# Four-layer transformer with linear and softmax attention and mixture-of-experts feed-forwards

A Trainium2 kernel in raw Bass, and a series of changes to it. Each change is traced through the code, then its result is given.

The kernel keeps sixteen batches of 128 tokens in the SBUF tensor `K.x` and runs a linear attention, three softmax-attention layers each with a feed-forward stage, and a fourth attention with a feed-forward over dequantised weights. `pipeline` drives the attention stages on every engine: a few static steps, a hardware loop over pairs of steps, and a static tail, with different steps of one batch spread over neighbouring bodies. `groups` drives the feed-forward stages over four groups of four batches. PE writes matmuls and transposes to PSUM banks, ACT and DVE evacuate them, GpSimd builds blocked operands, and SP and ACT issue the loads. Named semaphores order the engines, and `Chain` makes DVE wait for its own earlier writes.

## The kernel

This version passes the check below. Parts that the changes do not touch are left out, as marked.

~~~python
from contextlib import ExitStack
from types import SimpleNamespace
import concourse.bass as bass
from concourse import mybir
F32 = mybir.dt.float32
BF16 = mybir.dt.bfloat16
I32 = mybir.dt.int32
U8 = mybir.dt.uint8
ALU = mybir.AluOpType
ACT = mybir.ActivationFunctionType
AX = mybir.AxisListType
B, T, D = 16, 128, 128
H, HD = 16, 8
G = 4
NG = H // G
HD3 = 64
E = 8
GB = 4
NT = GB * T
LN_EXP = "natural_log_exp_and_others"
NEG = -1.5 * 2.0 ** 127
EPS = 1e-5
COLS = ["ln1_s", "ln1_b", "ln2_s", "ln2_b", "bq1", "bk1", "bq2", "bk2", "qn_w", "qn_b", "kn_w", "kn_b"]
ROWS = [("bq0", D), ("bk0", D), ("bv0", D), ("scale0", D), ("bo", D), ("bv1", D), ("bp1", D), ("bv2", D),
        ("bout2", D), ("bu3", D), ("bg1", E), ("br2", E)]
ROW_AT = {}
# ... lines 27 to 30 left out
NROW = _at
NCOL = len(COLS)
SEMS = (
    "a_done a_ready c3_ready c_ready centre_step cols_loaded consts_loaded consts_ready deq_ready exp3_done "
    "exp_done int_loaded k3n_ready kblk_ready l3_hr_step l3_rec_step l3_res_step l3_rstd_ready "
    "l3_rstd_step l3_split_step l3_stat_step l3_var_ready l3_xn_ready lin_f_ready lin_f_step lin_kv_done "
    "lin_kv_ready lin_o_done lin_o_ready lin_o_step lin_p_done lin_p_ready lin_qT_done lin_qT_ready lin_ratio_ready "
    "lin_root_ready lin_root_step lin_rstd_ready lin_rstd_step lin_stat_step lin_var_ready lin_w_loaded lin_xT_done "
    "lin_xT_ready lin_xn_ready m33_ready m3_ready mT_done mT_ready masks_loaded oT_done oT_ready on3_done on_ready "
    "out_done part_step pc_ready prow2_ready pv3_done pv_done q3n_ready q_done qblk_ready qk_done qkv_ready rec_step "
    "res_step rh_ready rows_loaded rstd2_ready rstd2_step rstd_ready rstd_step s3_done s3_ready s_ready set_step "
    "smax_done sp_step spe_ready spl_ready split_step spu_ready spz_ready sq_ready ss_ready stat_step v_done "
    "var2_ready var2_step var_ready w3_centred w3_loaded x1_step x3_done xT_done xT_ready x_done x_loaded xn_ready "
    "y_done y_ready "
)
NGR = B // GB
FFN_COUNTS = {n: [NGR] * 4 for n in ("var_ready", "rstd_step", "rstd_ready", "stat_step", "xn_ready", "xT_ready", "xT_done")}
# ... lines 48 to 53 left out
class From:
    def __init__(self, sem, base):
        self.sem, self.base = sem, base
def wait(eng, sem, value):
    if isinstance(sem, From):
        sem, value = sem.sem, value + sem.base
    if not (isinstance(value, int) and value <= 0):
        eng.wait_ge(sem, value)
class Chain:
    def __init__(self, eng, sem, k, per):
        self.eng, self.sem, self.base, self.per, self.n = eng, sem, k * per, per, 0
        if isinstance(sem, From):
            self.sem, self.base = sem.sem, k * per + sem.base
    def link(self, ins):
        self.n += 1
        ins.then_inc(self.sem, 1)
        self.eng.wait_ge(self.sem, self.base + self.n)
    def done(self):
        assert self.n == self.per, (self.n, self.per)
# ... lines 73 to 78 left out
    def static(self):
        return isinstance(self.i, int)
    def exists(self, count=B):
        return not self.static() or 0 <= self.c < count
    def within(self, count=B):
        return min(max(self.c, 0), count) if self.static() else self.n
def pipeline(eng, body, before, after):
    first, pairs = 1, (B - before - 1) // 2
    for c in range(-before, first):
        body(Step(0, c))
    with eng.Fori(0, pairs) as i:
        body(Step(i, first))
        body(Step(i, first + 1))
    for c in range(first + 2 * pairs, B + after):
        body(Step(0, c))
def batch(t, n):
    return t[:, n, :] if isinstance(n, int) else t[:, bass.ds(n, 1), :].rearrange("p a d -> p (a d)")
def attn_pe(nc, pe, K, lay):
    Wq, Wk, Wv, Wo = K.attn_w[lay]
    k0 = B * lay
    def transpose_x(s):
        k = s.n + k0
        wait(pe, K.xn_ready, k + 1)
        wait(pe, K.xT_done, k)
        wait(pe, K.oT_done, k0 + (s + -2).within())
        nc.tensor.transpose(K.pT[:, 0:T], K.xn[:, :], K.ident[:, :]).then_inc(K.xT_ready, 1)
    def project(s):
# ... lines 106 to 111 left out
        wait(pe, K.xT_done, k + 1)
        wait(pe, K.qk_done, k)
        wait(pe, K.v_done, k)
        nc.tensor.matmul(K.pP[:, 0:T], Wq, K.xT[:, s.par, :], start=True, stop=True)
        nc.tensor.matmul(K.pP[:, T:2 * T], Wk, src, start=True, stop=True)
        nc.tensor.matmul(K.pP[:, 2 * T:3 * T], src, Wv, start=True, stop=True).then_inc(K.qkv_ready, 1)
    def row_scores(s, g):
        k = s.n + k0
# ... lines 120 to 137 left out
    def transpose_max(s):
        k = s.n + k0
        wait(pe, K.m3_ready, k + 1)
        wait(pe, K.mT_done, k)
        wait(pe, K.y_done, k0 + (s + -1).within())
        nc.tensor.transpose(K.pMb[:, 0:T], K.m3[:, :], K.identb[:, :]).then_inc(K.mT_ready, 1)
    def col_scores(s, g):
        k = s.n + k0
        if g == 0:
            wait(pe, K.mT_done, k + 1)
            wait(pe, K.qblk_ready, k + 1)
        wait(pe, K.exp_done, 4 * k + g - 1)
        bank, r = K.pC[g % 2], slice(32 * g, 32 * g + 32)
# ... lines 151 to 187 left out
    def body(s):
        a, nx, pr = s + 1, s + 2, s + -1
        for g in range(NG):
            if s.exists():
                col_scores(s, g)
            if a.exists():
                row_scores(a, g)
            if g == 0:
                if pr.exists():
                    transpose_o(pr)
                if nx.exists():
                    transpose_x(nx)
            if g == 1 and pr.exists():
                out_project(pr)
            if g >= 1 and s.exists():
                probs_v(s, g - 1)
        if nx.exists():
            project(nx)
        if s.exists():
            probs_v(s, NG - 1)
        if a.exists():
            transpose_max(a)
    pipeline(pe, body, 3, 1)
def attn_act(nc, act, K, lay):
# ... lines 212 to 224 left out
    def keep_xT(s):
        wait(act, K.xT_ready, s.n + k0 + 1)
        if lay == 0:
            op = nc.scalar.activation(K.xT[:, s.par, :], K.pT[:, 0:T], ACT.Identity, scale=K.col("ln1_s"),
# ... lines 229 to 232 left out
    def keep_qk(s):
        wait(act, K.qkv_ready, s.n + k0 + 1)
        if lay == 0:
            nc.scalar.mul(K.qT[:, s.par, :], K.pP[:, 0:T], HD ** -0.5).then_inc(K.q_done, 1)
            nc.scalar.copy(K.kT[:, s.par, :], K.pP[:, T:2 * T]).then_inc(K.qk_done, 1)
        else:
            nc.scalar.activation(K.qT[:, s.par, :], K.pP[:, 0:T], ACT.Identity, scale=HD ** -0.5,
                                 bias=K.bqs[:, lay - 1:lay]).then_inc(K.q_done, 1)
            nc.scalar.activation(K.kT[:, s.par, :], K.pP[:, T:2 * T], ACT.Identity,
                                 bias=K.col(f"bk{lay}")).then_inc(K.qk_done, 1)
    def keep_mT(s):
        wait(act, K.mT_ready, s.n + k0 + 1)
        nc.scalar.copy(K.mT[:, :], K.pMb[:, 0:T]).then_inc(K.mT_done, 1)
    def exp(s, g):
        k = s.n + k0
        wait(act, K.c_ready, 4 * k + g + 1)
        wait(act, K.pv_done, 4 * k + g - 1)
        if lay and g == 0:
            wait(act, K.pc_ready, k - B + 1)
        bias = 0.0 if lay == 0 else K.pc[:, s.par, :]
        nc.scalar.activation(K.pt[:, g % 2, :], K.pC[g % 2][:, :], ACT.Exp, bias=bias).then_inc(K.exp_done, 1)
    def keep_oT(s):
        wait(act, K.oT_ready, s.n + k0 + 1)
        nc.scalar.copy(K.oT[:, :], K.pT[:, 0:T]).then_inc(K.oT_done, 1)
    if lay:
        act.wait_ge(K.consts_ready, K.n_consts)
    def body(s):
        a, nx, pr, st = s + 1, s + 2, s + -1, s + 3
        for g in range(NG):
            if s.exists():
                exp(s, g)
            if g == 0:
                if pr.exists():
                    keep_oT(pr)
                if nx.exists():
                    keep_xT(nx)
        if nx.exists():
            keep_qk(nx)
        if a.exists():
            keep_mT(a)
        if st.exists():
            rstd(st)
    pipeline(act, body, 3, 1)
def attn_dve(nc, dve, K, lay):
    k0 = B * lay
    def stats(s):
        k = s.n + k0
        c = Chain(dve, K.stat_step, k, 1)
        c.link(nc.vector.bn_stats(K.bn[:, :], batch(K.x, s.n)))
        nc.vector.memset(K.spare[:, :], 0.0)
        nc.vector.bn_aggr(K.mv[:, s.par, :], K.bn[:, :]).then_inc(K.var_ready, 1)
        if lay == 0:
            wait(dve, K.rstd_ready, k + 1)
            c = Chain(dve, K.var2_step, s.n, 1)
            c.link(nc.vector.tensor_tensor(K.var2a[:, :], K.mv[:, s.par, 1:2], K.rs[:, s.par, 0:1], ALU.mult))
            nc.vector.tensor_tensor(K.var2[:, :], K.var2a[:, :], K.rs[:, s.par, 0:1], ALU.mult).then_inc(K.var2_ready, 1)
    def normalise(s):
        k = s.n + k0
        wait(dve, K.rstd_ready, k + 1)
        wait(dve, K.xT_ready, k)
        if lay == 0:
            nc.vector.tensor_scalar(batch(K.x1, s.n), batch(K.x, s.n), K.mv[:, s.par, 0:1], K.rs[:, s.par, 0:1],
                                    ALU.subtract, ALU.mult).then_inc(K.x1_step, 1)
            wait(dve, K.rstd2_ready, s.n + 1)
            dve.wait_ge(K.x1_step, s.n + 1)
            nc.vector.tensor_scalar(K.xn[:, :], batch(K.x1, s.n), K.rs[:, s.par, 1:2], None,
                                    ALU.mult).then_inc(K.xn_ready, 1)
        else:
            nc.vector.tensor_scalar(K.xn[:, :], batch(K.x, s.n), K.mv[:, s.par, 0:1], K.rs[:, s.par, 0:1],
                                    ALU.subtract, ALU.mult).then_inc(K.xn_ready, 1)
    def keep_v(s):
        wait(dve, K.qk_done, s.n + k0 + 1)
        src = K.pP[:, 2 * T:3 * T].rearrange("p (h d) -> p h d", h=H)
        dst = K.vaug[:, s.par, :, 0:HD]
        if lay == 0:
            op = nc.vector.tensor_copy(dst, src)
        else:
            op = nc.vector.tensor_tensor(dst, src, K.row(f"bv{lay}").rearrange("p (h d) -> p h d", h=H), ALU.add)
        op.then_inc(K.v_done, 1)
    def row_max(s, g):
        wait(dve, K.s_ready, 4 * (s.n + k0) + g + 1)
        nc.vector.reduce_max(K.m[:, G * g:G * g + G], K.pS[g % 2][:, :].rearrange("p (a k) -> p a k", a=G),
                             AX.X).then_inc(K.smax_done, 1)
# ... lines 316 to 325 left out
    def normalise_o(s):
        k = s.n + k0
        dve.wait_ge(K.pv_done, 4 * k + 4)
        po = K.pO[:, 0:H * (HD + 1)].rearrange("p (h d) -> p h d", h=H)
        c = Chain(dve, K.rec_step, k, 1)
# ... lines 331 to 334 left out
    def residual(s):
        k = s.n + k0
        wait(dve, K.y_ready, k + 1)
        bias = K.row({0: "bo", 1: "bp1", 2: "bout2"}[lay])
        nc.vector.tensor_tensor(K.yb[:, :], K.pM[:, 0:D], bias, ALU.add).then_inc(K.y_done, 1)
        dve.wait_ge(K.y_done, k + 1)
        if lay == 0:
            c = Chain(dve, K.res_step, s.n, 1)
            c.link(nc.vector.tensor_tensor(batch(K.x1, s.n), batch(K.x1, s.n), K.yb[:, :], ALU.add))
            nc.vector.tensor_tensor(batch(K.x, s.n), batch(K.x, s.n), batch(K.x1, s.n), ALU.add).then_inc(K.x_done, 1)
        else:
            nc.vector.tensor_tensor(batch(K.x, s.n), batch(K.x, s.n), K.yb[:, :], ALU.add).then_inc(K.x_done, 1)
    def body(s):
        a, nx, pr, st = s + 1, s + 2, s + -1, s + 3
        if nx.exists():
            normalise(nx)
        for g in range(NG):
            if a.exists():
                row_max(a, g)
            if g == 1 and pr.exists():
                residual(pr)
        if a.exists():
            split_max(a)
        if s.exists():
            normalise_o(s)
        if nx.exists():
            keep_v(nx)
        if st.exists():
            stats(st)
    dve.wait_ge(K.x_done, K.x_before_attn[lay])
    pipeline(dve, body, 3, 1)
def attn_pool(nc, pool, K, lay):
    k0 = B * lay
    def body(s):
        nx = s + 2
        if not nx.exists():
            return
        k = nx.n + k0
        hm = K.hmask[:, :].unsqueeze(2).to_broadcast([D, G, T])
        wait(pool, K.qk_done, k + 1)
        if lay:
            nc.gpsimd.tensor_copy(K.pc[:, nx.par, :], batch(K.pcol[lay], nx.n)).then_inc(K.pc_ready, 1)
        nc.gpsimd.tensor_tensor(K.kblk[:, nx.par, :, :], K.kT[:, nx.par, :].unsqueeze(1).to_broadcast([D, G, T]), hm,
                                ALU.mult).then_inc(K.kblk_ready, 1)
        wait(pool, K.q_done, k + 1)
        nc.gpsimd.tensor_tensor(K.qblk[:, nx.par, :, :], K.qT[:, nx.par, :].unsqueeze(1).to_broadcast([D, G, T]), hm,
                                ALU.mult).then_inc(K.qblk_ready, 1)
    pipeline(pool, body, 3, 1)
def lin_pe(nc, pe, K):
# ... lines 384 to 387 left out
    def project(s):
# ... lines 389 to 393 left out
        nc.tensor.matmul(K.pP[:, D:2 * D], c, K.lin_w[:, 1, :], start=True, stop=True)
        nc.tensor.matmul(K.pP[:, 2 * D:3 * D], c, K.lin_w[:, 2, :], start=True, stop=True).then_inc(K.lin_p_ready, 1)
    def kv(s):
        wait(pe, K.lin_f_ready, s.n + 1)
# ... lines 398 to 400 left out
        nc.tensor.matmul(K.pM[:, 0:D + 1], K.feat[:, s.par, 1, :], K.linv[:, s.par, :], start=True,
                         stop=True).then_inc(K.lin_kv_ready, 1)
    def out(s):
        wait(pe, K.lin_qT_done, s.n + 1)
        wait(pe, K.lin_kv_done, s.n + 1)
        wait(pe, K.lin_o_done, s.n)
        nc.tensor.matmul(K.pO[:, 0:D + H], K.lqT[:, :], K.kvblk[:, :], start=True, stop=True).then_inc(K.lin_o_ready, 1)
    pe.wait_ge(K.lin_w_loaded, 48)
    pe.wait_ge(K.consts_loaded, 16)
    def body(s):
        nx = s + 2
        if s.exists():
            kv(s)
        if nx.exists():
            transpose_x(nx)
        if s.exists():
            out(s)
        if nx.exists():
            project(nx)
# ... lines 420 to 437 left out
    def body(s):
        a, nx, st = s + 1, s + 2, s + 3
        if s.exists():
            keep_qT(s)
        if nx.exists():
            keep_xT(nx)
        if a.exists():
            ratio(a)
        if st.exists():
            rstd(st)
    pipeline(act, body, 3, 0)
def lin_dve(nc, dve, K):
    def stats(s):
        c = Chain(dve, K.lin_stat_step, s.n, 1)
        c.link(nc.vector.bn_stats(K.bn[:, :], batch(K.x, s.n)))
        nc.vector.memset(K.spare[:, :], 0.0)
        nc.vector.bn_aggr(K.mv[:, s.par, :], K.bn[:, :]).then_inc(K.lin_var_ready, 1)
    def normalise(s):
        wait(dve, K.lin_rstd_ready, s.n + 1)
        wait(dve, K.lin_xT_ready, s.n)
        nc.vector.tensor_scalar(K.xn[:, :], batch(K.x, s.n), K.mv[:, s.par, 0:1], K.rs[:, s.par, 0:1],
                                ALU.subtract, ALU.mult).then_inc(K.lin_xn_ready, 1)
    def features(s):
# ... lines 461 to 464 left out
        c.link(nc.vector.tensor_tensor(K.ft[:, :, :], qk, K.row2("bq0", "bk0").rearrange("p (a d) -> p a d", a=2), ALU.add))
        nc.vector.tensor_tensor(K.linv[:, s.par, 0:D], K.pP[:, 2 * D:3 * D], K.row("bv0"), ALU.add).then_inc(K.lin_p_done, 1)
        c.link(nc.vector.tensor_scalar(K.ft[:, :, :], K.ft[:, :, :], 0.0, 1e-6, ALU.max, ALU.add))
        c.link(nc.vector.tensor_tensor(K.ft[:, :, :], K.ft[:, :, :], K.isp[:, :].unsqueeze(1).to_broadcast(two), ALU.mult))
# ... lines 469 to 488 left out
    def residual(s):
# ... lines 490 to 496 left out
        dve.wait_ge(K.lin_o_done, s.n + 1)
        nc.vector.tensor_tensor(batch(K.x, s.n), batch(K.x, s.n), K.yb[:, :], ALU.add).then_inc(K.x_done, 1)
    dve.wait_ge(K.x_loaded, 16)
    def body(s):
        a, nx, st = s + 1, s + 2, s + 3
        if s.exists():
            within_heads(s)
        if nx.exists():
            normalise(nx)
        if a.exists():
            features(a)
        if s.exists():
            residual(s)
        if st.exists():
            stats(st)
    pipeline(dve, body, 3, 0)
def groups(eng, body):
    with eng.Fori(0, B // GB - 1) as i:
        body(i, True)
    body(B // GB - 1, False)
def ffn_pe(nc, pe, K, kind):
    F = K.ffn[kind]
    NE, HB = F.experts, F.blocks
    def transpose_x(g):
        wait(pe, F.xn_ready, g + 1)
# ... lines 522 to 535 left out
    def hidden(g, e):
        for hb in range(HB):
            v = e * HB + hb
            if kind in (1, 2):
                wait(pe, F.h_done, g * (NE * HB) + max(v - 3, 0))
                nc.tensor.matmul(K.pH[v % 4][:, :], F.w1[:, e, hb * T:(hb + 1) * T], K.xTg[:, :], start=True,
                                 stop=True).then_inc(F.h_ready.sem, 1)
            else:
                for q, w, free in ((0, F.w1, F.silu_done), (1, F.w2, F.h_done)):
# ... lines 545 to 572 left out
    def body(g, more):
        hidden(g, 0)
        for e in range(NE):
            if e + 1 < NE:
                hidden(g, e + 1)
            if e == 0 and kind in (1, 2):
                weights_T(g)
            if e == NE - 1 and more:
                transpose_x(g + 1)
            down(g, e)
        if kind in (1, 2):
            down_bias(g)
        if more:
            logits(g + 1)
    groups(pe, body)
def ffn_act(nc, act, K, kind):
    F = K.ffn[kind]
    NE, HB = F.experts, F.blocks
# ... lines 591 to 609 left out
    def hidden(g, e):
        for hb in range(HB):
            v = e * HB + hb
            u = g * (NE * HB) + v
            if kind in (1, 2):
# ... lines 615 to 617 left out
                nc.scalar.activation(K.hT[:, e % 2, hb, :], K.pH[v % 4][:, :], ACT.Relu,
                                     bias=F.b1[:, v:v + 1]).then_inc(F.h_done.sem, 1)
            else:
                wait(act, F.a_ready, u + 1)
# ... lines 622 to 627 left out
    def body(g, more):
        if NE > 1:
            gate_exp(g)
        for e in range(NE):
            hidden(g, e)
            if e == 1 and kind in (1, 2):
                keep_wT(g)
        if more:
            if kind in (0, 3):
                act.preload_act_table_set(LN_EXP)
            rstd(g + 1)
            keep_xT(g + 1)
# ... lines 640 to 642 left out
def ffn_dve(nc, dve, K, kind):
    F = K.ffn[kind]
    NE, HB = F.experts, F.blocks
    src = K.x1 if kind == 0 else K.x
    f4 = [T, GB, E]
    def stats(g):
        c = Chain(dve, F.stat_step, g, 1)
        for b in range(GB):
            op = nc.vector.bn_stats(K.bng[:, b, :], batch(src, g * GB + b))
        c.link(op)
        nc.vector.memset(K.spare[:, :], 0.0)
        for b in range(GB):
            op = nc.vector.bn_aggr(K.mvg[:, b, :], K.bng[:, b, :])
        op.then_inc(F.var_ready.sem, 1)
    def normalise(g):
        wait(dve, F.rstd_ready, g + 1)
        wait(dve, F.xT_ready, g)
        for b in range(GB):
            op = nc.vector.tensor_scalar(K.xg[:, b, :], batch(src, g * GB + b), K.mvg[:, b, 0:1], K.rsg[:, b:b + 1],
                                         ALU.subtract, ALU.mult)
        op.then_inc(F.xn_ready.sem, 1)
    def first_max(c, onehot):
        c.link(nc.vector.reduce_max(K.gm[:, :], K.gl[:, :, :], AX.X))
        c.link(nc.vector.tensor_tensor(onehot, K.gl[:, :, :], K.gm[:, :].unsqueeze(2).to_broadcast(f4), ALU.is_equal))
        c.link(nc.vector.tensor_tensor(onehot, onehot, K.desc[:, :].unsqueeze(1).to_broadcast(f4), ALU.mult))
        c.link(nc.vector.reduce_max(K.gi[:, :], onehot, AX.X))
        c.link(nc.vector.tensor_tensor(onehot, onehot, K.gi[:, :].unsqueeze(2).to_broadcast(f4), ALU.is_equal))
    def gating(g):
        wait(dve, F.l_ready, g + 1)
        pl = K.pP[:, 0:GB * E].rearrange("p (b e) -> p b e", b=GB)
        c = Chain(dve, F.gate_step, g, 17 if kind == 0 else 8)
        if kind == 0:
            c.link(nc.vector.tensor_copy(K.gl[:, :, :], pl))
            first_max(c, K.g1[:, :, :])
            c.link(nc.vector.tensor_copy(K.gm1[:, :], K.gm[:, :]))
            c.link(nc.vector.scalar_tensor_tensor(K.gl[:, :, :], K.g1[:, :, :], NEG, K.gl[:, :, :], ALU.mult, ALU.add))
            first_max(c, K.g2[:, :, :])
            nc.vector.tensor_tensor(K.gd[:, 0:GB], K.gm[:, :], K.gm1[:, :], ALU.subtract).then_inc(F.d_ready.sem, 1)
            wait(dve, F.e_ready, g + 1)
            c.link(nc.vector.tensor_scalar(K.gs[:, :], K.ge[:, 0:GB], 1.0, None, ALU.add))
            c.link(nc.vector.reciprocal(K.gs[:, :], K.gs[:, :]))
            c.link(nc.vector.tensor_tensor(K.g2[:, :, :], K.g2[:, :, :], K.ge[:, 0:GB].unsqueeze(2).to_broadcast(f4), ALU.mult))
# ... lines 685 to 731 left out
    def body(g, more):
        if NE > 1:
            gating(g)
        for e in range(NE):
            if kind in (0, 3):
                product(g, e)
            if e == max(NE - 2, 0) and more:
                stats(g + 1)
            if e:
                add_up(g, e - 1)
        if more:
            normalise(g + 1)
        add_up(g, NE - 1)
        if kind in (1, 2):
            add_up(g, NE)
# ... lines 747 to 749 left out
class Uses:
    ORDER = [("oT0", -1), ("oT1", -1), ("y", -1), ("xT", 2), ("Q0", 2), ("Q1", 2), ("K0", 2), ("K1", 2), ("m", 1),
             ("V0", 2), ("V1", 2), ("QT0", 2), ("QT1", 2), ("KT0", 2), ("KT1", 2)]
    def __init__(self):
        self.total, self.looped = 0, None
    def of(self, s):
        n = len(self.ORDER)
        if s.static():
            if self.looped is not None:
                self.total, self.looped = self.looped + n * 2 * ((B - 3 - 1) // 2), None
            start = self.total
        else:
            if self.looped is None:
                self.looped = self.total
            base = self.looped + n * (s.c - 1)
            start = s.i * (2 * n) + base
        names = [name for name, d in self.ORDER if (s + d).exists()]
        at = {name: start + j for j, name in enumerate(names)}
        even = self.total if s.static() else base
        self.bank = {name: (even + j) % 2 for j, name in enumerate(names)}
        if s.static():
# ... lines 771 to 773 left out
def attn3_pe(nc, pe, K):
# ... lines 775 to 790 left out
    def transpose_qk(s, which):
        wait(pe, (K.q3n_ready, K.k3n_ready)[which], s.n + 1)
        for half in range(2):
            bank = free(f"{'QK'[which]}T{half}")
# ... lines 795 to 811 left out
    def col_scores(s, u):
        if u == 0:
            wait(pe, K.a_done, uses.start - (6 if (s + 1).exists() else 0))
        wait(pe, K.exp3_done, 4 * s.n + u - 1)
        r = slice(64 * (u % 2), 64 * (u % 2) + 64)
# ... lines 817 to 850 left out
    def body(s):
        uses.of(s)
        a, nx, pr = s + 1, s + 2, s + -1
        for u in range(4):
            if s.exists():
                col_scores(s, u)
            if a.exists():
                row_scores(a, u)
            if u == 0 and pr.exists():
                transpose_o(pr)
            if u >= 1 and s.exists():
                probs_v(s, u - 1)
            if u == 1:
                if pr.exists():
                    out_project(pr)
                if nx.exists():
                    transpose_x(nx)
            if u == 2 and nx.exists():
                project(nx, 0)
                project(nx, 1)
        if s.exists():
            probs_v(s, 3)
        if a.exists():
            transpose_max(a)
        if nx.exists():
            project(nx, 2)
            transpose_qk(nx, 0)
            transpose_qk(nx, 1)
    pipeline(pe, body, 3, 1)
def attn3_act(nc, act, K):
# ... lines 881 to 895 left out
    def keep_v(s):
        for half in range(2):
            nc.scalar.copy(K.v3[:, s.par, half * 8:(half + 1) * 8, 0:HD3],
                           taken(f"V{half}")[:, :].rearrange("p (h d) -> p h d", h=8)).then_inc(K.a_done, 1)
# ... lines 900 to 904 left out
    def keep_qkT(s, which):
        dst = (K.q3T, K.k3T)[which]
        w, b = ((K.qn8[:, 0:1], K.qn8[:, 1:2]), (K.col("kn_w"), K.col("kn_b")))[which]
        for half in range(2):
            nc.scalar.activation(dst[:, s.par, half * 4:(half + 1) * 4, :].rearrange("p a q -> p (a q)"),
                                 taken(f"{'QK'[which]}T{half}")[:, :], ACT.Identity, scale=w, bias=b).then_inc(K.a_done, 1)
    def exp(s, u):
        wait(act, K.c3_ready, 4 * s.n + u + 1)
        wait(act, K.pv3_done, 4 * s.n + u - 1)
        nc.scalar.activation(K.pt[:, u % 2, :], K.pC[u % 2][:, :], ACT.Exp).then_inc(K.exp3_done, 1)
    def keep_oT(s):
        for half in range(2):
            nc.scalar.copy(K.o3T[:, half * 4:(half + 1) * 4, :].rearrange("p a q -> p (a q)"),
                           taken(f"oT{half}")[:, :]).then_inc(K.a_done, 1)
    def body(s):
        uses.of(s)
        a, nx, pr, st = s + 1, s + 2, s + -1, s + 3
        for u in range(4):
            if s.exists():
                exp(s, u)
            if u == 0 and pr.exists():
                keep_oT(pr)
            if u == 1:
                if pr.exists():
                    wait(act, K.x3_done, pr.n)
                    nc.scalar.copy(K.yb[:, :], taken("y")[:, 0:D]).then_inc(K.a_done, 1)
                if nx.exists():
                    nc.scalar.copy(K.xT[:, nx.par, :], taken("xT")[:, 0:T]).then_inc(K.a_done, 1)
            if u == 2 and nx.exists():
                keep_qk(nx, 0)
                keep_qk(nx, 1)
        if a.exists():
            nc.scalar.copy(K.mT[:, :], taken("m")[:, :].bitcast(BF16)[:, 0:T]).then_inc(K.a_done, 1)
        if nx.exists():
            keep_v(nx)
            head_rstd(nx)
            keep_qkT(nx, 0)
            keep_qkT(nx, 1)
        if st.exists():
            rstd(st)
    pipeline(act, body, 3, 1)
def attn3_dve(nc, dve, K):
    uses = Uses()
    def stats(s):
        c = Chain(dve, K.l3_stat_step, s.n, 1)
        c.link(nc.vector.bn_stats(K.bn[:, :], batch(K.x, s.n)))
        nc.vector.memset(K.spare[:, :], 0.0)
        nc.vector.bn_aggr(K.mv[:, s.par, :], K.bn[:, :]).then_inc(K.l3_var_ready, 1)
    def normalise(s):
        wait(dve, K.l3_rstd_ready, s.n + 1)
        nc.vector.tensor_scalar(K.xn[:, :], batch(K.x, s.n), K.mv[:, s.par, 0:1], K.rs[:, s.par, 0:1],
                                ALU.subtract, ALU.mult).then_inc(K.l3_xn_ready, 1)
    def row_max(s, u):
# ... lines 958 to 968 left out
    def normalise_o(s, u):
        wait(dve, K.pv3_done, 4 * s.n + u + 1)
        po = K.pO3[u % 2][:, 0:4 * (HD3 + 1)].rearrange("p (a d) -> p a d", a=4)
        out = K.on3[:, :].rearrange("p (j a b d) -> p j a b d", j=2, a=4, b=2)[:, u // 2, :, u % 2, :]
# ... lines 973 to 981 left out
    def head_norm(s, which):
        if which == 0:
            wait(dve, K.rh_ready, s.n + 1)
        op = nc.vector.tensor_tensor(K.qk3n[:, which, :].rearrange("p (h d) -> p h d", h=H),
                                     K.qk3[:, which, :].rearrange("p (h d) -> p h d", h=H),
                                     K.rh[:, which * H:(which + 1) * H].unsqueeze(2).to_broadcast([T, H, HD3]), ALU.mult)
        op.then_inc((K.q3n_ready, K.k3n_ready)[which], 1)
    def residual(s):
        wait(dve, K.a_done, uses.at["y"] + 1)
        c = Chain(dve, K.l3_res_step, s.n, 1)
        c.link(nc.vector.tensor_tensor(K.y3[:, :], K.yb[:, :], K.row("bu3"), ALU.add))
        nc.vector.tensor_tensor(batch(K.x, s.n), batch(K.x, s.n), K.y3[:, :], ALU.add).then_inc(K.x3_done, 1)
    dve.wait_ge(K.x_done, K.x_before_attn[3])
    def body(s):
        uses.of(s)
        a, nx, pr, st = s + 1, s + 2, s + -1, s + 3
        if nx.exists():
            normalise(nx)
        for u in range(4):
            if a.exists():
                row_max(a, u)
            if u >= 1 and s.exists():
                normalise_o(s, u - 1)
            if u == 2 and pr.exists():
                residual(pr)
        if a.exists():
            split_max(a)
        if s.exists():
            normalise_o(s, 3)
        if nx.exists():
            squares(nx)
            head_norm(nx, 0)
            head_norm(nx, 1)
        if st.exists():
            stats(st)
# ... lines 1017 to 1021 left out
    def body(s):
        uses.of(s)
        if (s + 2).exists():
            wait(pool, K.a_done, uses.at["K1"] + 1)
            nc.gpsimd.tensor_tensor(K.sq3[:, :, :], K.qk3[:, :, :], K.qk3[:, :, :], ALU.mult).then_inc(K.sq_ready, 1)
    pipeline(pool, body, 3, 1)
CONSTS = [("ident", T), ("blockmask", T), ("headmask", H), ("hmask", G), ("desc", E), ("selc", H), ("causal", T),
          ("causalT", T), ("row0", T)]
NCONST = sum(w for _, w in CONSTS)
CONST_AT = {}
# ... lines 1032 to 1104 left out
def before_layer3(nc, dve, K):
    for n, w in enumerate((K.w3qkv[:, 0, :], K.w3qkv[:, 1, :])):
# ... lines 1107 to 1112 left out
        nc.vector.tensor_tensor(heads, heads, K.rec[:, :].unsqueeze(2).to_broadcast([T, H, HD3]),
                                ALU.add).then_inc(K.w3_centred, 1)
        dve.wait_ge(K.w3_centred, n + 1)
    nc.vector.memset(K.v3[:, :, :, HD3:HD3 + 1], 1.0)
    dve.wait_ge(K.int_loaded, 48)
    nc.vector.tensor_scalar(K.wint[:, :], K.wint[:, :].bitcast(I32), 1.0 / 127.0, None, ALU.mult).then_inc(K.deq_ready, 1)
def build(nc, a, out):
    ctx = ExitStack()
    with ctx:
        def sb(name, shape, dt=F32):
            return ctx.enter_context(nc.sbuf_tensor(name, shape, dt))
        K = SimpleNamespace()
# ... lines 1125 to 1162 left out
        K.causalT, K.row0 = sb("causalTb", [T, T], BF16), sb("row0b", [T, T], BF16)
        K.sel = sb("sel", [T, H, T], BF16)
        K.eps, K.bqs, K.qn8 = sb("eps", [128, 1]), sb("bqs", [D, 2]), sb("qn8", [128, 2])
        prow = sb("prow", [128, B, T], BF16)
        K.prow = {1: prow, 2: prow}
        K.pcol = {1: sb("pcol1", [T, B, 1]), 2: sb("pcol2", [T, B, 1])}
        K.spare, K.pc = sb("spare", [T, 1]), sb("pc", [T, 2, 1])
        K.mcol, K.mrow = sb("mcol", [T, 2, B], U8), sb("mrow", [1, 2, B * T], U8)
        K.amf = sb("amf", [T, 2, T])
        K.amask, K.amaskT = sb("amask", [T, 3, T], BF16), sb("amaskT", [T, 3, T], BF16)
        shared = sb("shared", [128, 2 * 4 * NT])
        K.sp, K.isp = shared[:, 2048:2816].rearrange("p (a d) -> p a d", a=6), sb("isp", [128, D])
        K.ctx, K.xT = sb("ctx", [D, 2, T]), sb("xT", [D, 2, T])
# ... lines 1176 to 1197 left out
        bank = [ctx.enter_context(nc.psum_tensor(f"bank{n}", [128, 512], F32)) for n in range(8)]
# ... lines 1199 to 1201 left out
        K = SimpleNamespace(**{**vars(K), **{n: ctx.enter_context(nc.semaphore(n)) for n in SEMS.split()}})
        K.ctx_loaded = [ctx.enter_context(nc.semaphore(f"ctx_loaded{n}")) for n in range(2)]
        K.attn_w_loaded = [ctx.enter_context(nc.semaphore(f"attn_w_loaded{n}")) for n in range(3)]
        ffn_sems = {n: ctx.enter_context(nc.semaphore(f"ffn_{n}")) for n in FFN_COUNTS}
        K.ffn = {}
        for kind in range(4):
            F = SimpleNamespace(scale=1.0, w_loaded=ctx.enter_context(nc.semaphore(f"ffn_w_loaded{kind}")),
# ... lines 1209 to 1222 left out
        K.x_before_attn = {0: 16, 1: 33, 2: 50, 3: 67}
        K.x_before_ffn = {0: 32, 1: 49, 2: 66, 3: 68}
        K.n_consts = 1
        block = ctx.enter_context(nc.Block())
        @block.sync
        def _(sp):
            sp.dma_start(K.x[:, :, :], a.x).then_inc(K.x_loaded, 16)
            sp.dma_start(K.consts[:, :], a.consts).then_inc(K.consts_loaded, 16)
            sp.dma_start(K.rows[:, :], a.rows.partition_broadcast(128)).then_inc(K.rows_loaded, 16)
            sp.dma_start(K.cols[:, :], a.cols).then_inc(K.cols_loaded, 16)
            sp.dma_start(K.mcol[:, :, :].bitcast(I32), a.mcol).then_inc(K.masks_loaded, 16)
            sp.dma_start(K.mrow[:, :, :].bitcast(I32), a.mrow).then_inc(K.masks_loaded, 16)
            sp.dma_start(K.amf[:, :, :], a.amf).then_inc(K.masks_loaded, 32)
            ctxT = a.ctxT
            def load_ctx(s):
                src = ctxT[s.n] if s.static() else ctxT[bass.ds(s.n, 1)].rearrange("a d t -> d (a t)")
                sp.dma_start(K.ctx[:, s.par, :], src).then_inc(K.ctx_loaded[s.par], 16)
            def lin(s):
                if s.c >= 2 or not s.static():
                    wait(sp, K.lin_p_ready, s.n - 1)
                load_ctx(s)
            pipeline(sp, lin, 0, 0)
            for lay in (1, 2):
                def attn(s):
                    wait(sp, K.qkv_ready, s.n + B * lay - 1)
                    load_ctx(s)
                sp.wait_ge(K.lin_p_ready, B)
                pipeline(sp, attn, 0, 0)
            sp.wait_ge(K.qkv_ready, 3 * B)
            uses = Uses()
            def attn3(s):
                uses.of(s)
                if s.exists() or s.c < 0:
                    wait(sp, K.a_ready, uses.start)
                if (s + 3).exists():
                    load_ctx(s + 3)
            pipeline(sp, attn3, 3, 1)
            for g in range(B // GB):
                wait(sp, K.ffn[3].acc_done, g + 1)
                sp.dma_start(out.rearrange("b t d -> t b d")[:, g * GB:(g + 1) * GB, :],
                             K.x[:, g * GB:(g + 1) * GB, :]).then_inc(K.out_done, 16)
            sp.wait_ge(K.out_done, 16 * (B // GB))
        @block.scalar
        def _(act):
            act.dma_start(K.lin_w[:, :, :], a.lin_w).then_inc(K.lin_w_loaded, 48)
            act.dma_start(K.wsmall[0][:, :, :], a.attn_w[0]).then_inc(K.attn_w_loaded[0], 64)
            act.dma_start(gates[:, :, :], a.gates).then_inc(F0.w_loaded, 16)
            act.dma_start(w0_1, a.w0_1.rearrange("e d h -> d e h")).then_inc(F0.w_loaded, 16)
            act.dma_start(w0_2, a.w0_2.rearrange("e d h -> d e h")).then_inc(F0.w_loaded, 16)
            act.dma_start(w0_3, a.w0_3).then_inc(F0.w_loaded, 16)
            for n, F, w, w2, aw, aw2 in ((1, F1, w1_1, w1_2, a.w1_1, a.w1_2), (2, F2, w2_1, w2_2, a.w2_1, a.w2_2)):
                act.dma_start(K.wsmall[n][:, :, :], a.attn_w[n]).then_inc(K.attn_w_loaded[n], 64)
                act.dma_start(F.w1, aw.rearrange("e d h -> d e h")).then_inc(F.w_loaded, 16)
                act.dma_start(w2[:, :, :, :], aw2).then_inc(F.w_loaded, 16)
                act.dma_start(b1s[:, n - 1, :], a.b1s[n - 1]).then_inc(F.w_loaded, 16)
                act.dma_start(b2s[:, n - 1, :], a.b2s[n - 1]).then_inc(F.w_loaded, 32)
            act.dma_start(K.w3qkv[:, :, :], a.w3qkv).then_inc(K.w3_loaded, 48)
            act.dma_start(K.wu[:, :, :], a.wu).then_inc(K.w3_loaded, 16)
            act.dma_start(K.wint[:, :].bitcast(I32), a.wint).then_inc(K.int_loaded, 48)
            setup_act(nc, act, K)
            lin_act(nc, act, K)
# ... lines 1284 to 1289 left out
        def _(dve):
            setup_dve(nc, dve, K)
            lin_dve(nc, dve, K)
            for lay in range(3):
                if lay == 2:
                    before_layer2(nc, dve, K)
                attn_dve(nc, dve, K, lay)
                ffn_dve(nc, dve, K, lay)
            before_layer3(nc, dve, K)
            attn3_dve(nc, dve, K)
            ffn_dve(nc, dve, K, 3)
        @block.tensor
        def _(pe):
            lin_pe(nc, pe, K)
            for lay in range(3):
                if lay == 2:
                    pe.wait_ge(K.prow2_ready, 1)
                attn_pe(nc, pe, K, lay)
                ffn_pe(nc, pe, K, lay)
            attn3_pe(nc, pe, K)
            ffn_pe(nc, pe, K, 3)
        @block.gpsimd
        def _(pool):
            for lay in range(3):
                attn_pool(nc, pool, K, lay)
            attn3_pool(nc, pool, K)
INPUTS = ["x", "ctxT", "lin_w", "attn_w", "gates", "w0_1", "w0_2", "w0_3", "w1_1", "w1_2", "w2_1", "w2_2", "b1s", "b2s",
          "w3qkv", "wu", "wint", "rows", "cols", "consts", "mcol", "mrow", "amf"]
def constants(np):
    p, c = np.arange(128)[:, None], np.arange(128)[None, :]
    r16 = np.arange(16)[None, :]
    parts = {
        "ident": p == c, "blockmask": p // HD == c // HD, "headmask": p // HD == r16,
        "hmask": p % 32 // HD == np.arange(G)[None, :], "desc": np.zeros((128, 1)) + (E - np.arange(E)[None, :]),
        "selc": (p % H == r16) & (p < 3 * H), "causal": (c > p) * NEG, "causalT": (p > c) * NEG, "row0": (p == 0) & (c >= 0),
    }
    return np.concatenate([np.asarray(parts[n], np.float32) for n, _ in CONSTS], axis=1)
def lay_out(np, v):
    f = {n: np.ascontiguousarray(a) for n, a in v.items()}
    d = {"x": f["x"].transpose(1, 0, 2), "ctxT": f["ctx_1024"].transpose(0, 2, 1)}
    d["lin_w"] = np.stack([f[f"L0_xattn_W{n}"] for n in "qkv"], 1)
    kv = f["L1_xattn_Wkv"]
    d["attn_w"] = np.stack([
        np.stack([f["L0_ffn_wq"], f["L0_ffn_wk"], f["L0_ffn_wv"], f["L0_ffn_wo"]], 1),
        np.stack([f["L1_xattn_Wq"], kv[:, :D], kv[:, D:], f["L1_xattn_Wp"]], 1),
        np.stack([f[f"L2_xattn_W{n}"].T for n in ("q", "k", "v", "out")], 1)])
    d["gates"] = np.stack([f["L0_ffn_gate_w"], f["L1_ffn_w_gate"], f["L2_ffn_Wr"]], 1)
    d["w0_1"], d["w0_2"], d["w0_3"] = f["L0_ffn_w1"], f["L0_ffn_w2"], f["L0_ffn_w3"]
    d["w1_1"], d["w1_2"], d["w2_1"], d["w2_2"] = f["L1_ffn_W1"], f["L1_ffn_W2"], f["L2_ffn_W1"], f["L2_ffn_W2"]
    for n in ("w0_3", "w1_2", "w2_2"):
        d[n] = d[n].reshape(E, -1, 128, D).transpose(2, 0, 1, 3)
    d["b1s"] = np.stack([f[f"L{n}_ffn_b1"].reshape(E * 4, 128).T for n in (1, 2)])
    d["b2s"] = np.stack([f[f"L{n}_ffn_b2"] for n in (1, 2)])
    d["w3qkv"] = np.stack([f[f"L3_xattn_W{n}"].T for n in "qkv"], 1)
    d["wu"] = f["L3_xattn_Wu"].T.reshape(8, 128, D).transpose(1, 0, 2)
    down = f["L3_ffn_w_down"].T.reshape(3, 128, D).transpose(1, 0, 2).reshape(128, 3 * D)
    d["wint"] = np.concatenate([f["L3_ffn_w_gate"].T, f["L3_ffn_w_up"].T, down], 1)
    bkv = f["L1_xattn_bkv"]
    rows = {"bq0": "L0_xattn_bq", "bk0": "L0_xattn_bk", "bv0": "L0_xattn_bv", "scale0": "L0_xattn_scale", "bo": "L0_ffn_bo",
            "bp1": "L1_xattn_bp", "bv2": "L2_xattn_bv", "bout2": "L2_xattn_bout", "bu3": "L3_xattn_bu",
            "bg1": "L1_ffn_b_gate", "br2": "L2_ffn_br"}
    d["rows"] = np.concatenate([bkv[D:] if n == "bv1" else f[rows[n]].reshape(-1) for n, _ in ROWS])
    twice = lambda n: np.concatenate([f[n], f[n]])
    d["cols"] = np.stack([f["L0_ffn_ln1_scale"], f["L0_ffn_ln1_shift"], f["L0_ffn_ln2_scale"], f["L0_ffn_ln2_shift"],
                          f["L1_xattn_bq"], bkv[:D], f["L2_xattn_bq"], f["L2_xattn_bk"], twice("L3_xattn_qn_w"),
                          twice("L3_xattn_qn_b"), twice("L3_xattn_kn_w"), twice("L3_xattn_kn_b")], 1)
    d["consts"] = constants(np)
    m1, m2 = (f[n].view(np.uint8) for n in ("mask_BxS2_bf1", "mask_BxS2_bf0"))
    d["mcol"] = np.ascontiguousarray(np.stack([m1.T, m2.T], 1)).view(np.int32)
    d["mrow"] = np.stack([m1.reshape(-1), m2.reshape(-1)])[None].view(np.int32)
    d["amf"] = np.stack([f["mask_SxS2_ff0"], f["mask_SxS2_ff0"].T], 1)
    return {n: np.ascontiguousarray(d[n]) for n in INPUTS}
def kernel(**inputs):
    import numpy as np
    import concourse.bacc as bacc
    from concourse.bass_utils import run_bass_kernel_spmd
    nc = bacc.Bacc("TRN2", target_bir_lowering=False, num_devices=1)
    arrays = lay_out(np, inputs)
    a = SimpleNamespace(**{n: nc.dram_tensor(f"in_{n}", v.shape, mybir.dt.from_np(v.dtype), kind="ExternalInput").ap()
                           for n, v in arrays.items()})
    out = nc.dram_tensor("out_x", (B, T, D), F32, kind="ExternalOutput").ap()
    build(nc, a, out)
    r = run_bass_kernel_spmd(nc, [{f"in_{n}": v for n, v in arrays.items()}], core_ids=[0])
    return r.results[0]["out_x"]
~~~

## The check

Each version is built for the chip and then run in the instruction-level simulator with its race detector on. The run must end, and the outputs must be finite and agree with the reference within bounds. A version can fail by a data race (a PSUM bank conflict among them), a semaphore race, a deadlock, NaN or inf, wrong values, a read of memory that it has not written, or a refusal by the build. The simulator fills memory that was never written with NaN and refuses most reads of bytes that still belong to an earlier tile.

## Change 1, to the kernel above

~~~diff
--- before.py
+++ after.py
@@ -279,7 +279,7 @@
         k = s.n + k0
         c = Chain(dve, K.stat_step, k, 1)
         c.link(nc.vector.bn_stats(K.bn[:, :], batch(K.x, s.n)))
-        nc.vector.memset(K.spare[:, :], 0.0)
+        dve.wait_ge(K.x_loaded, 16)
         nc.vector.bn_aggr(K.mv[:, s.par, :], K.bn[:, :]).then_inc(K.var_ready, 1)
         if lay == 0:
             wait(dve, K.rstd_ready, k + 1)
@@ -450,7 +450,6 @@
     def stats(s):
         c = Chain(dve, K.lin_stat_step, s.n, 1)
         c.link(nc.vector.bn_stats(K.bn[:, :], batch(K.x, s.n)))
-        nc.vector.memset(K.spare[:, :], 0.0)
         nc.vector.bn_aggr(K.mv[:, s.par, :], K.bn[:, :]).then_inc(K.lin_var_ready, 1)
     def normalise(s):
         wait(dve, K.lin_rstd_ready, s.n + 1)
@@ -650,7 +649,6 @@
         for b in range(GB):
             op = nc.vector.bn_stats(K.bng[:, b, :], batch(src, g * GB + b))
         c.link(op)
-        nc.vector.memset(K.spare[:, :], 0.0)
         for b in range(GB):
             op = nc.vector.bn_aggr(K.mvg[:, b, :], K.bng[:, b, :])
         op.then_inc(F.var_ready.sem, 1)
@@ -948,7 +946,7 @@
     def stats(s):
         c = Chain(dve, K.l3_stat_step, s.n, 1)
         c.link(nc.vector.bn_stats(K.bn[:, :], batch(K.x, s.n)))
-        nc.vector.memset(K.spare[:, :], 0.0)
+        dve.wait_ge(K.x_loaded, 16)
         nc.vector.bn_aggr(K.mv[:, s.par, :], K.bn[:, :]).then_inc(K.l3_var_ready, 1)
     def normalise(s):
         wait(dve, K.l3_rstd_ready, s.n + 1)
@@ -1166,7 +1164,7 @@
         prow = sb("prow", [128, B, T], BF16)
         K.prow = {1: prow, 2: prow}
         K.pcol = {1: sb("pcol1", [T, B, 1]), 2: sb("pcol2", [T, B, 1])}
-        K.spare, K.pc = sb("spare", [T, 1]), sb("pc", [T, 2, 1])
+        K.pc = sb("pc", [T, 2, 1])
         K.mcol, K.mrow = sb("mcol", [T, 2, B], U8), sb("mrow", [1, 2, B * T], U8)
         K.amf = sb("amf", [T, 2, T])
         K.amask, K.amaskT = sb("amask", [T, 3, T], BF16), sb("amaskT", [T, 3, T], BF16)
@@ -1226,12 +1224,12 @@
         block = ctx.enter_context(nc.Block())
         @block.sync
         def _(sp):
-            sp.dma_start(K.x[:, :, :], a.x).then_inc(K.x_loaded, 16)
+            sp.dma_start(K.x[:, :, :], a.x.rearrange("b t d -> t b d")).then_inc(K.x_loaded, 16)
             sp.dma_start(K.consts[:, :], a.consts).then_inc(K.consts_loaded, 16)
             sp.dma_start(K.rows[:, :], a.rows.partition_broadcast(128)).then_inc(K.rows_loaded, 16)
             sp.dma_start(K.cols[:, :], a.cols).then_inc(K.cols_loaded, 16)
-            sp.dma_start(K.mcol[:, :, :].bitcast(I32), a.mcol).then_inc(K.masks_loaded, 16)
-            sp.dma_start(K.mrow[:, :, :].bitcast(I32), a.mrow).then_inc(K.masks_loaded, 16)
+            sp.dma_start(K.mcol[:, :, :], a.mcol).then_inc(K.masks_loaded, 16)
+            sp.dma_start(K.mrow[:, :, :], a.mrow).then_inc(K.masks_loaded, 16)
             sp.dma_start(K.amf[:, :, :], a.amf).then_inc(K.masks_loaded, 32)
             ctxT = a.ctxT
             def load_ctx(s):
@@ -1269,11 +1267,11 @@
             act.dma_start(gates[:, :, :], a.gates).then_inc(F0.w_loaded, 16)
             act.dma_start(w0_1, a.w0_1.rearrange("e d h -> d e h")).then_inc(F0.w_loaded, 16)
             act.dma_start(w0_2, a.w0_2.rearrange("e d h -> d e h")).then_inc(F0.w_loaded, 16)
-            act.dma_start(w0_3, a.w0_3).then_inc(F0.w_loaded, 16)
+            act.dma_start(w0_3, a.w0_3.rearrange("e (h p) d -> p e h d", p=128)).then_inc(F0.w_loaded, 16)
             for n, F, w, w2, aw, aw2 in ((1, F1, w1_1, w1_2, a.w1_1, a.w1_2), (2, F2, w2_1, w2_2, a.w2_1, a.w2_2)):
                 act.dma_start(K.wsmall[n][:, :, :], a.attn_w[n]).then_inc(K.attn_w_loaded[n], 64)
                 act.dma_start(F.w1, aw.rearrange("e d h -> d e h")).then_inc(F.w_loaded, 16)
-                act.dma_start(w2[:, :, :, :], aw2).then_inc(F.w_loaded, 16)
+                act.dma_start(w2[:, :, :, :], aw2.rearrange("e (h p) d -> p e h d", p=128)).then_inc(F.w_loaded, 16)
                 act.dma_start(b1s[:, n - 1, :], a.b1s[n - 1]).then_inc(F.w_loaded, 16)
                 act.dma_start(b2s[:, n - 1, :], a.b2s[n - 1]).then_inc(F.w_loaded, 32)
             act.dma_start(K.w3qkv[:, :, :], a.w3qkv).then_inc(K.w3_loaded, 48)
@@ -1326,7 +1324,7 @@
     return np.concatenate([np.asarray(parts[n], np.float32) for n, _ in CONSTS], axis=1)
 def lay_out(np, v):
     f = {n: np.ascontiguousarray(a) for n, a in v.items()}
-    d = {"x": f["x"].transpose(1, 0, 2), "ctxT": f["ctx_1024"].transpose(0, 2, 1)}
+    d = {"x": f["x"], "ctxT": f["ctx_1024"].transpose(0, 2, 1)}
     d["lin_w"] = np.stack([f[f"L0_xattn_W{n}"] for n in "qkv"], 1)
     kv = f["L1_xattn_Wkv"]
     d["attn_w"] = np.stack([
@@ -1336,8 +1334,6 @@
     d["gates"] = np.stack([f["L0_ffn_gate_w"], f["L1_ffn_w_gate"], f["L2_ffn_Wr"]], 1)
     d["w0_1"], d["w0_2"], d["w0_3"] = f["L0_ffn_w1"], f["L0_ffn_w2"], f["L0_ffn_w3"]
     d["w1_1"], d["w1_2"], d["w2_1"], d["w2_2"] = f["L1_ffn_W1"], f["L1_ffn_W2"], f["L2_ffn_W1"], f["L2_ffn_W2"]
-    for n in ("w0_3", "w1_2", "w2_2"):
-        d[n] = d[n].reshape(E, -1, 128, D).transpose(2, 0, 1, 3)
     d["b1s"] = np.stack([f[f"L{n}_ffn_b1"].reshape(E * 4, 128).T for n in (1, 2)])
     d["b2s"] = np.stack([f[f"L{n}_ffn_b2"] for n in (1, 2)])
     d["w3qkv"] = np.stack([f[f"L3_xattn_W{n}"].T for n in "qkv"], 1)
@@ -1355,8 +1351,8 @@
                           twice("L3_xattn_qn_b"), twice("L3_xattn_kn_w"), twice("L3_xattn_kn_b")], 1)
     d["consts"] = constants(np)
     m1, m2 = (f[n].view(np.uint8) for n in ("mask_BxS2_bf1", "mask_BxS2_bf0"))
-    d["mcol"] = np.ascontiguousarray(np.stack([m1.T, m2.T], 1)).view(np.int32)
-    d["mrow"] = np.stack([m1.reshape(-1), m2.reshape(-1)])[None].view(np.int32)
+    d["mcol"] = np.stack([m1.T, m2.T], 1)
+    d["mrow"] = np.stack([m1.reshape(-1), m2.reshape(-1)])[None]
     d["amf"] = np.stack([f["mask_SxS2_ff0"], f["mask_SxS2_ff0"].T], 1)
     return {n: np.ascontiguousarray(d[n]) for n in INPUTS}
 def kernel(**inputs):
~~~

The change drops the `K.spare` memsets from the four `stats` functions, putting an `x_loaded` wait in two of them, and moves the `x`, `w0_3` and `w2` reordering from `lay_out` into DMA patterns, with masks loaded as bytes. Two things are to be checked: whether `bn_aggr` starts only after the `bn_stats` results it reads are complete, and whether each rewritten load matches its destination in shape, dtype and element order.

Every `stats` passes a `bn_stats` through `c.link`, which runs `ins.then_inc(self.sem, 1)` and then `self.eng.wait_ge(self.sem, self.base + self.n)`. In `ffn_dve` the last of GB = 4 `bn_stats` is linked, and the first three stand before it on DVE, ahead of any `bn_aggr`. The Trainium skill's VectorE page says that a semaphore removes the stale same-engine read. The memsets wrote `K.spare`, which `bn_aggr` does not read. The `x_loaded` waits repeat one that DVE passed at the head of `lin_dve`. The linked wait on the last `bn_stats` covers the earlier ones on DVE too, so `bn_aggr` reads finished results.

`batch` takes `t[:, n, :]`, so `K.x` is token, batch, feature. `f["x"]` is (16, 128, 128), and the load's rearrange turns it into (128, 16, 128). For the weights, `"e (h p) d -> p e h d"` sends row 128h + p to (p, e, h), the order of the removed reshape and transpose. The masks are uint8 arrays of 128×2×16 and 1×2×2048, equal to `K.mcol` and `K.mrow` in shape and dtype. Each load fills its destination in order, without a cast.

Verdict: it passes the check.

Result: the version passed the check.

## Change 2, on top of change 1

~~~diff
--- before.py
+++ after.py
@@ -37,7 +37,7 @@
     "lin_kv_ready lin_o_done lin_o_ready lin_o_step lin_p_done lin_p_ready lin_qT_done lin_qT_ready lin_ratio_ready "
     "lin_root_ready lin_root_step lin_rstd_ready lin_rstd_step lin_stat_step lin_var_ready lin_w_loaded lin_xT_done "
     "lin_xT_ready lin_xn_ready m33_ready m3_ready mT_done mT_ready masks_loaded oT_done oT_ready on3_done on_ready "
-    "out_done part_step pc_ready prow2_ready pv3_done pv_done q3n_ready q_done qblk_ready qk_done qkv_ready rec_step "
+    "out_done part_step prow2_ready pv3_done pv_done q3n_ready q_done qblk_ready qk_done qkv_ready rec_step "
     "res_step rh_ready rows_loaded rstd2_ready rstd2_step rstd_ready rstd_step s3_done s3_ready s_ready set_step "
     "smax_done sp_step spe_ready spl_ready split_step spu_ready spz_ready sq_ready ss_ready stat_step v_done "
     "var2_ready var2_step var_ready w3_centred w3_loaded x1_step x3_done xT_done xT_ready x_done x_loaded xn_ready "
@@ -247,9 +247,7 @@
         k = s.n + k0
         wait(act, K.c_ready, 4 * k + g + 1)
         wait(act, K.pv_done, 4 * k + g - 1)
-        if lay and g == 0:
-            wait(act, K.pc_ready, k - B + 1)
-        bias = 0.0 if lay == 0 else K.pc[:, s.par, :]
+        bias = 0.0 if lay == 0 else batch(K.pcol[lay], s.n)
         nc.scalar.activation(K.pt[:, g % 2, :], K.pC[g % 2][:, :], ACT.Exp, bias=bias).then_inc(K.exp_done, 1)
     def keep_oT(s):
         wait(act, K.oT_ready, s.n + k0 + 1)
@@ -279,7 +277,6 @@
         k = s.n + k0
         c = Chain(dve, K.stat_step, k, 1)
         c.link(nc.vector.bn_stats(K.bn[:, :], batch(K.x, s.n)))
-        dve.wait_ge(K.x_loaded, 16)
         nc.vector.bn_aggr(K.mv[:, s.par, :], K.bn[:, :]).then_inc(K.var_ready, 1)
         if lay == 0:
             wait(dve, K.rstd_ready, k + 1)
@@ -372,8 +369,6 @@
         k = nx.n + k0
         hm = K.hmask[:, :].unsqueeze(2).to_broadcast([D, G, T])
         wait(pool, K.qk_done, k + 1)
-        if lay:
-            nc.gpsimd.tensor_copy(K.pc[:, nx.par, :], batch(K.pcol[lay], nx.n)).then_inc(K.pc_ready, 1)
         nc.gpsimd.tensor_tensor(K.kblk[:, nx.par, :, :], K.kT[:, nx.par, :].unsqueeze(1).to_broadcast([D, G, T]), hm,
                                 ALU.mult).then_inc(K.kblk_ready, 1)
         wait(pool, K.q_done, k + 1)
@@ -946,7 +941,6 @@
     def stats(s):
         c = Chain(dve, K.l3_stat_step, s.n, 1)
         c.link(nc.vector.bn_stats(K.bn[:, :], batch(K.x, s.n)))
-        dve.wait_ge(K.x_loaded, 16)
         nc.vector.bn_aggr(K.mv[:, s.par, :], K.bn[:, :]).then_inc(K.l3_var_ready, 1)
     def normalise(s):
         wait(dve, K.l3_rstd_ready, s.n + 1)
~~~

The change removes the GpSimd copy into `K.pc` and its semaphore `pc_ready`, so that `exp` takes its bias from `K.pcol[lay]`, and deletes two `x_loaded` waits. Two things are to be checked: whether `K.pcol[lay]` is fully written before `exp` reads it without `pc_ready`, and whether the activation's bias operand may be a slice that `batch` addresses with a loop register.

The removed copy read `K.pcol[lay]` after `wait(pool, K.qk_done, k + 1)`, and the only other semaphore awaited in `attn_pool` is `q_done`. ACT raises both in `keep_qk`, so any order between the writer of `K.pcol` and that copy came through ACT. `exp` runs on ACT itself: the body calls `keep_qk(nx)` with nx = s + 2, so a step's `keep_qk` stands two bodies ahead of its `exp`, and the Trainium skill's PSUM page calls ScalarE's queue strict FIFO. ACT has also passed `act.wait_ge(K.consts_ready, K.n_consts)` before either. The new read is therefore ordered at least as late as the old one. The name `pc_ready`, its increment and its wait leave together, so ACT awaits nothing missing.

`K.pcol[lay]` is [T, B, 1] in fp32. `batch` returns `t[:, n, :]` or a `bass.ds(n, 1)` slice flattened, a [128, 1] column either way. The ScalarE page allows a [128, 1] pointer bias; the register moves its start by 4 bytes a step, which keeps fp32 alignment. In the two `stats`, `c.link` still waits for `bn_stats`.

Verdict: it passes the check.

Result: the version passed the check.

## Change 3, on top of change 1

~~~diff
--- before.py
+++ after.py
@@ -450,6 +450,7 @@
     def stats(s):
         c = Chain(dve, K.lin_stat_step, s.n, 1)
         c.link(nc.vector.bn_stats(K.bn[:, :], batch(K.x, s.n)))
+        dve.wait_ge(K.x_loaded, 16)
         nc.vector.bn_aggr(K.mv[:, s.par, :], K.bn[:, :]).then_inc(K.lin_var_ready, 1)
     def normalise(s):
         wait(dve, K.lin_rstd_ready, s.n + 1)
@@ -649,6 +650,7 @@
         for b in range(GB):
             op = nc.vector.bn_stats(K.bng[:, b, :], batch(src, g * GB + b))
         c.link(op)
+        dve.wait_ge(K.x_loaded, 16)
         for b in range(GB):
             op = nc.vector.bn_aggr(K.mvg[:, b, :], K.bng[:, b, :])
         op.then_inc(F.var_ready.sem, 1)
@@ -673,7 +675,7 @@
             c.link(nc.vector.tensor_copy(K.gl[:, :, :], pl))
             first_max(c, K.g1[:, :, :])
             c.link(nc.vector.tensor_copy(K.gm1[:, :], K.gm[:, :]))
-            c.link(nc.vector.scalar_tensor_tensor(K.gl[:, :, :], K.g1[:, :, :], NEG, K.gl[:, :, :], ALU.mult, ALU.add))
+            c.link(nc.vector.scalar_tensor_tensor(K.gl[:, :, :], K.g1[:, :, :], 2.0 * NEG, K.gl[:, :, :], ALU.mult, ALU.add))
             first_max(c, K.g2[:, :, :])
             nc.vector.tensor_tensor(K.gd[:, 0:GB], K.gm[:, :], K.gm1[:, :], ALU.subtract).then_inc(F.d_ready.sem, 1)
             wait(dve, F.e_ready, g + 1)
@@ -946,7 +948,6 @@
     def stats(s):
         c = Chain(dve, K.l3_stat_step, s.n, 1)
         c.link(nc.vector.bn_stats(K.bn[:, :], batch(K.x, s.n)))
-        dve.wait_ge(K.x_loaded, 16)
         nc.vector.bn_aggr(K.mv[:, s.par, :], K.bn[:, :]).then_inc(K.l3_var_ready, 1)
     def normalise(s):
         wait(dve, K.l3_rstd_ready, s.n + 1)
~~~

The change doubles the constant that `gating` multiplies by `K.g1` before the second `first_max`, adds `x_loaded` waits in two `stats` functions and removes one in `attn3_dve`. Two things are to be checked: whether `bn_aggr` in `attn3_dve` still follows the completed write of `K.bn`, and whether `2.0 * NEG` is a finite fp32 value that leaves the entries of `K.gl` where `K.g1` is zero unchanged.

In `attn3_dve`, `Chain(dve, K.l3_stat_step, s.n, 1)` sets the base to s.n. Its `link` increments `l3_stat_step` when `bn_stats` completes and makes DVE wait for s.n + 1 before `bn_aggr`. The deleted `x_loaded` wait ordered nothing about `K.bn`, so that pair stays ordered. The two added waits repeat one already passed at the head of `lin_dve`.

`NEG` is `-1.5 * 2.0 ** 127`, which fits below the fp32 limit of just under 2^128. `2.0 * NEG` is -1.5 × 2^128, beyond that limit. The Trainium skill's VectorE page says that a constant is an fp32 instruction immediate, so the operand becomes minus infinity.

`first_max` multiplies the matches by `K.desc`, whose eight values 8 to 1 differ, and keeps the entry equal to the maximum. `K.g1` thus holds one 1 and seven 0s for each token and batch. `scalar_tensor_tensor` computes `K.g1` times the constant plus `K.gl`: 0 times minus infinity is NaN, and NaN plus a logit is NaN. Seven of every eight entries of `K.gl` turn NaN in the first group of layer 0's gating.

Verdict: it produces NaN or inf.

Result: the version produced NaN or inf.

~~~text
NonfiniteError: gl has 3584 nan elements, 87.5%
~~~

## Change 4, to the kernel above

~~~diff
--- before.py
+++ after.py
@@ -83,7 +83,8 @@
     def within(self, count=B):
         return min(max(self.c, 0), count) if self.static() else self.n
 def pipeline(eng, body, before, after):
-    first, pairs = 1, (B - before - 1) // 2
+    first = 2
+    pairs = (B - before - first) // 2
     for c in range(-before, first):
         body(Step(0, c))
     with eng.Fori(0, pairs) as i:
@@ -511,8 +512,9 @@
             stats(st)
     pipeline(dve, body, 3, 0)
 def groups(eng, body):
-    with eng.Fori(0, B // GB - 1) as i:
-        body(i, True)
+    body(0, True)
+    with eng.Fori(1, B // GB - 1) as g:
+        body(g, True)
     body(B // GB - 1, False)
 def ffn_pe(nc, pe, K, kind):
     F = K.ffn[kind]
@@ -756,12 +758,12 @@
         n = len(self.ORDER)
         if s.static():
             if self.looped is not None:
-                self.total, self.looped = self.looped + n * 2 * ((B - 3 - 1) // 2), None
+                self.total, self.looped = self.looped + n * 2 * ((B - 3 - 2) // 2), None
             start = self.total
         else:
             if self.looped is None:
                 self.looped = self.total
-            base = self.looped + n * (s.c - 1)
+            base = self.looped + n * (s.c - 2)
             start = s.i * (2 * n) + base
         names = [name for name, d in self.ORDER if (s + d).exists()]
         at = {name: start + j for j, name in enumerate(names)}
~~~

The change starts the `pipeline` loop at step 2, adjusts `Uses` to match, and runs the first group of `groups` outside its loop. Two things are to be checked: whether step numbers, `par` and the counts and banks of `Uses` continue unbroken into and out of the loop on every engine, and whether `groups` runs each group exactly once with the semaphore values its bodies await.

With before = 3, `pairs` is (16 - 3 - 2) // 2 = 5. Static steps run -3 to 1, the loop covers 2 to 11 in pairs, and the tail starts at `first + 2 * pairs` = 12. A trip advances two steps, so the two-slot parity holds from trip to trip. Inside the loop s - 1 is at least 1 and s + 3 at most 14, so every step that `exists` assumes is real. With before = 0, steps 0 and 1 are static and seven trips cover 2 to 15.

In `Uses`, n is 15. Steps -3 to 1 have 0, 11, 12, 12 and 15 existing uses, 50 in all. The base adds `n * (s.c - 2)`, so steps 2 and 3 start at 50 and 65; each trip adds 30, which keeps the bank parity. After the loop the total is 50 + 150 = 200, where step 12 belongs.

`groups` runs `body(0, True)`, then 1 and 2 in the loop, then 3 with False. Waits and chains compute from g, and `wait` skips only integer values of 0 or less, so group 0 awaits the same counts.

Verdict: it passes the check.

Result: the version passed the check.

## Change 5, on top of change 1

~~~diff
--- before.py
+++ after.py
@@ -301,7 +301,7 @@
             nc.vector.tensor_scalar(K.xn[:, :], batch(K.x, s.n), K.mv[:, s.par, 0:1], K.rs[:, s.par, 0:1],
                                     ALU.subtract, ALU.mult).then_inc(K.xn_ready, 1)
     def keep_v(s):
-        wait(dve, K.qk_done, s.n + k0 + 1)
+        wait(dve, K.qkv_ready, s.n + k0 + 1)
         src = K.pP[:, 2 * T:3 * T].rearrange("p (h d) -> p h d", h=H)
         dst = K.vaug[:, s.par, :, 0:HD]
         if lay == 0:
@@ -372,8 +372,6 @@
         k = nx.n + k0
         hm = K.hmask[:, :].unsqueeze(2).to_broadcast([D, G, T])
         wait(pool, K.qk_done, k + 1)
-        if lay:
-            nc.gpsimd.tensor_copy(K.pc[:, nx.par, :], batch(K.pcol[lay], nx.n)).then_inc(K.pc_ready, 1)
         nc.gpsimd.tensor_tensor(K.kblk[:, nx.par, :, :], K.kT[:, nx.par, :].unsqueeze(1).to_broadcast([D, G, T]), hm,
                                 ALU.mult).then_inc(K.kblk_ready, 1)
         wait(pool, K.q_done, k + 1)
@@ -450,6 +448,7 @@
     def stats(s):
         c = Chain(dve, K.lin_stat_step, s.n, 1)
         c.link(nc.vector.bn_stats(K.bn[:, :], batch(K.x, s.n)))
+        dve.wait_ge(K.x_loaded, 16)
         nc.vector.bn_aggr(K.mv[:, s.par, :], K.bn[:, :]).then_inc(K.lin_var_ready, 1)
     def normalise(s):
         wait(dve, K.lin_rstd_ready, s.n + 1)
@@ -649,6 +648,7 @@
         for b in range(GB):
             op = nc.vector.bn_stats(K.bng[:, b, :], batch(src, g * GB + b))
         c.link(op)
+        dve.wait_ge(K.x_loaded, 16)
         for b in range(GB):
             op = nc.vector.bn_aggr(K.mvg[:, b, :], K.bng[:, b, :])
         op.then_inc(F.var_ready.sem, 1)
~~~

The change makes `keep_v` wait on `qkv_ready` instead of `qk_done`, removes the GpSimd copy into `K.pc`, and adds `x_loaded` waits in two `stats` functions. Two things are to be checked: whether `keep_v` may read `K.pP` while `keep_qk` can be reading the same bank, and whether `pc_ready` and `K.pc` still receive what `exp` waits for and reads in layers 1 and 2.

`project` writes q, k and v into columns 0 to 383 of `K.pP`, 1536 bytes of one 2048-byte bank, and its last matmul raises `qkv_ready`. On ACT, `keep_qk` waits for `s.n + k0 + 1` on that semaphore and reads the first 256 columns on all 128 partitions; its second read raises `qk_done`. On DVE, `keep_v` now waits for the same count of `qkv_ready` and reads columns 256 to 383.

In layer 0, step 0, both waits are for 1. One increment from PE releases both engines, and no wait orders DVE's read of v against ACT's reads of q and k. The Trainium skill's PSUM page forbids two engines in one bank and quadrant together, reads against reads included; on the chip this raises a collision and corrupts data.

The removed line held `.then_inc(K.pc_ready, 1)` and the write of `K.pc`. In layer 1, `exp(s, 0)` at step 0 waits for k - B + 1 = 1, which that increment no longer supplies. This second fault needs layer 1, while the bank conflict arises at the first batch of layer 0.

Verdict: it fails with a data race.

Result: the version failed with a data race.

~~~text
PsumBankConflict: PSUM bank conflict (core 0): Activation READ(bank1) and the earlier DVE READ(bank1) both use PSUM bank 1, partitions 0-31, and nothing orders them: the earlier instruction is DVE instruction #445 and engine Activation is only synchronized with DVE instructions through #444. Two engines may not access one 2048-byte PSUM bank within the same 32-partition quadrant at the same time, reads included and whether or not their bytes overlap (here partitions 0-127 on DVE and 0-127 on Activation): the bank is one single-ported RAM per partition and the hardware does not arbitrate. On trn2 the NEFF runs to completion and NRT reports TRAINIUM_NC_ERROR_TYPE_PSUM_COLLISION (NRT_EXEC_COMPLETED_WITH_ERR, code 1004), a colliding read can return corrupted data and a colliding Activation or DVE write is mostly dropped; measured for every pairing of a PE write, an Activation read or write and a DVE read or write in one block, clean across quadrants and across banks. Order the two with a semaphore wait, or put them on different banks. (neuron-cc's scheduler fences such pairs, in a pass concourse does not run; Tile serializes the accesses to each PSUM bank.)
[cut]
~~~
